# A change to a kernel

A Trainium2 kernel in raw Bass. Each change is traced through the code before it is run; then its result is given, and at the end why.

## The inputs

The reference program's inputs, by name, type and shape:

~~~text
x: float32 [64, 64, 128]
ctx_1024: float32 [64, 64, 128]
mask_BxS2_ik1: int32 [64, 64]
L0_attn_W_qkv: float32 [384, 128]
L0_attn_W_proj: float32 [128, 128]
L0_xattn_Wq: float32 [128, 128]
L0_xattn_bq: float32 [128]
L0_xattn_Wk: float32 [128, 128]
L0_xattn_bk: float32 [128]
L0_xattn_Wv: float32 [128, 128]
L0_xattn_bv: float32 [128]
L0_xattn_Wo: float32 [128, 128]
L0_xattn_bo: float32 [128]
L0_xattn_temperature: float32 [16, 1, 1]
L0_ffn_router_w: float32 [8, 128]
L0_ffn_router_b: float32 [8]
L0_ffn_gate_w: float32 [8, 512, 128]
L0_ffn_up_w: float32 [8, 512, 128]
L0_ffn_down_w: float32 [8, 128, 512]
L1_attn_Wq: float32 [128, 1024]
L1_attn_Wk: float32 [128, 1024]
L1_attn_Wv: float32 [128, 1024]
L1_attn_Wo: float32 [1024, 128]
L1_attn_bo: float32 [128]
L1_ffn_clip_x: float32 [1]
L1_ffn_clip_down: float32 [1]
L1_ffn_w_gate: float32 [352, 128]
L1_ffn_w_up: float32 [352, 128]
L1_ffn_w_down: float32 [128, 352]
~~~

## The kernel

This version passes the check below. Parts that the changes do not touch are left out, as marked.

~~~python
from contextlib import ExitStack
import numpy as np
import concourse.bass as bass
from concourse import mybir
P = 128
B, T, C = 64, 64, 128
NU = B * T // P
H = 16
D0 = C // H
EPS = 1e-5
NEG = -1e30
F32 = mybir.dt.float32
BF16 = mybir.dt.bfloat16
I32 = mybir.dt.int32
# ... lines 15 to 21 left out
    step(0, 0, prev=False, nxt=True)
# ... lines 23 to 29 left out
    step(0, 0, prev=False, nxt=2)
# ... lines 31 to 33 left out
    for blk in range(n_blocks - 3, n_blocks):
        step(blk, blk % 2, prev=True, nxt=min(2, n_blocks - 1 - blk))
    epilogue()
def run_blocks_farther(eng, n_blocks, prologue, step, epilogue):
    prologue()
    step(0, 0, prev=False, nxt=3)
    with eng.Fori(0, n_blocks // 2 - 2) as i:
        step(i * 2 + 1, 1, prev=True, nxt=3)
        step(i * 2 + 2, 0, prev=True, nxt=3)
    for blk in range(n_blocks - 3, n_blocks):
        step(blk, blk % 2, prev=True, nxt=n_blocks - 1 - blk)
    epilogue()
def wait_here(eng, sem, value, passed):
    eng.wait_ge(sem, value)
    eng.sem_inc(passed, 1)
# ... lines 49 to 56 left out
def run_phase(nc, phase, *args, **named):
    with nc.cleanup_on_exit():
        phase(nc, *args, **named)
# ... lines 60 to 65 left out
        block = ctx.enter_context(nc.Block())
        @block.sync
        def _(sp):
            for _, staged, name in narrowed:
                sp.dma_start(staged[:], k.d[name]).then_inc(staged_in, 16)
            sp.dma_start(k.ident[:], k.d["c_ident"]).then_inc(k.loaded, 16)
            sp.dma_start(k.ones_row[:], k.d["c_ones_row"]).then_inc(k.loaded, 16)
            sp.dma_start(k.X[:], k.d["x"].rearrange("(u r) t d -> (r t) u d", r=2)).then_inc(k.loaded, 16)
        @block.vector
        def _(dve):
            dve.wait_ge(staged_in, 16 * len(narrowed))
            for dst, staged, _ in narrowed:
                nc.vector.tensor_copy(dst[:], staged[:])
def narrow_attention_phase(nc, k, cross):
    UB = 4
    NB = NU // UB
    BB = 2 * UB
    TOK = UB * P
# ... lines 84 to 89 left out
    with ExitStack() as ctx:
        def sb(name, shape, dt=F32):
            return ctx.enter_context(nc.sbuf_tensor(f"{n}_{name}", shape, dt))
        def ps(name, shape):
            return ctx.enter_context(nc.psum_tensor(f"{n}_{name}_ps", shape, F32))
        def sem(name):
            return nc.alloc_semaphore(f"{n}_{name}")
        wq = sb("wq", [P, C])
        wk = sb("wk", [P, C])
        wv = sb("wv", [P, 2, C // 2])
        wo = sb("wo", [P, C])
# ... lines 101 to 104 left out
        bias_row = sb("bias_row", [P, C])
# ... lines 106 to 131 left out
        weights = sem("weights")
# ... lines 133 to 166 left out
        passed = sem("passed")
        N_WEIGHTS = 10 if cross else 5
        block = ctx.enter_context(nc.Block())
        def later(number, least):
            return not isinstance(number, int) or number >= least
# ... lines 172 to 174 left out
        def _(sp):
# ... lines 176 to 185 left out
            def prologue():
                load_ctx(0, 0)
                load_ctx(1, 1)
            def step(blk, p, prev, nxt):
                if nxt == 2 and cross:
                    wait_here(sp, v_ps, blk + 1, passed)
                    load_ctx(blk + 2, p)
            run_blocks_far(sp, NB, prologue, step, lambda: None)
        @block.gpsimd
        def _(pool):
# ... lines 196 to 213 left out
            def prologue():
# ... lines 215 to 228 left out
            def step(blk, p, prev, nxt):
                if nxt:
                    spread_k(blk + 1, 1 - p)
                if nxt == 2:
                    power(blk + 2)
                add_bias(blk)
            run_blocks_far(pool, NB, prologue, step, lambda: None)
        @block.tensor
        def _(pe):
# ... lines 238 to 260 left out
            def scores(blk, u, p):
# ... lines 262 to 268 left out
                rows = [slice(64 * r, 64 * r + 64) for r in range(2)]
# ... lines 270 to 311 left out
            def prologue():
                pe.wait_ge(k.loaded, 3 * 16)
                pe.wait_ge(weights, 16 * N_WEIGHTS)
# ... lines 315 to 362 left out
        def _(act):
            def evacuate_xT(nb):
# ... lines 365 to 367 left out
                nc.scalar.activation(xnT[:], G_ps[:], ACT.Copy).then_inc(xnT_ready, 1)
            def evacuate_k(nb):
# ... lines 370 to 374 left out
                else:
                    nc.scalar.activation(KT[:], G_ps[:], ACT.Copy).then_inc(kT_ready, 1)
            def evacuate_q(nb, p):
# ... lines 378 to 383 left out
                else:
                    nc.scalar.activation(QT[:, p, :], G_ps[:], ACT.Copy).then_inc(qT_ready, 1)
# ... lines 386 to 394 left out
            def evacuate_oT(blk):
# ... lines 396 to 398 left out
                nc.scalar.activation(OT[:], G_ps[:], ACT.Copy).then_inc(oT_ready, 1)
            def exponentials(blk, u):
                act.wait_ge(d_ready, blk * UB + u + 1)
                nc.scalar.activation(E[:, u % 2, :], E[:, u % 2, :], ACT.Exp,
                                     scale=1.0 if cross else float(D0) ** -0.5).then_inc(e_ready, 1)
            def evacuate_e(blk, u):
# ... lines 405 to 408 left out
                nc.scalar.activation(ET[:, u % 2, :], ET_ps[:], ACT.Copy).then_inc(et_ready, 1)
            def prologue():
                act.wait_ge(weights, 16 * N_WEIGHTS)
                if cross:
                    act.wait_ge(bias_ps, 1)
                    nc.scalar.activation(bias_row[:], PV_ps[:, 0:C], ACT.Copy).then_inc(bias_ready, 1)
# ... lines 415 to 444 left out
        def _(dve):
            def statistics(nb):
# ... lines 447 to 449 left out
                wait_here(dve, stats_done, nb * 2 + 1, passed)
# ... lines 451 to 454 left out
                nc.vector.tensor_scalar(var_eps[:], mv[:, :, 1], EPS, None, ALU.add).then_inc(var_ready, 1)
# ... lines 456 to 474 left out
            def normalise_o(blk, u, p):
# ... lines 476 to 482 left out
                nc.vector.tensor_tensor(O[:, p, u, :].rearrange("p (j r e) -> p j r e", j=PAIRS, r=2),
                                        pv[:, :, 0:2 * D0].rearrange("p j (r e) -> p j r e", r=2),
                                        rsum[:].rearrange("p (j r) -> p j r", r=2).unsqueeze(3)
                                        .broadcast_to([P, PAIRS, 2, D0]), ALU.mult).then_inc(o_ready, 1)
            def add_residual(blk):
# ... lines 488 to 491 left out
                nc.vector.tensor_tensor(x, G_ps[:].rearrange("p (u c) -> p u c", u=UB), x, ALU.add).then_inc(x_done, 1)
            def prologue():
# ... lines 494 to 496 left out
                dve.wait_ge(weights, 16 * N_WEIGHTS)
                if cross:
                    nc.vector.reciprocal(temp[:], temp[:]).then_inc(q_tables, 1)
                    dve.wait_ge(q_tables, 1)
                    nc.vector.tensor_scalar(qscale[:], temp[:], float(D0) ** -0.5, None, ALU.mult).then_inc(q_tables, 1)
                    dve.wait_ge(q_tables, 2)
                    nc.vector.tensor_scalar(qbias[:], bq[:], qscale[:, 0:1], None, ALU.mult).then_inc(q_tables, 1)
# ... lines 504 to 507 left out
            def step(blk, p, prev, nxt):
                for u in range(UB):
                    if u == 2 and prev:
                        add_residual(blk - 1)
                    if u == 2 and nxt == 2:
                        normalise(blk + 2)
                    if u + LAG < UB or nxt:
                        subtract_max(*ahead(blk, u, p, LAG)[:2])
                    if u == 0 and nxt == 2:
                        statistics(blk + 2)
                    normalise_o(blk, u, p)
            run_blocks_far(dve, NB, prologue, step, lambda: add_residual(NB - 1))
def mixture_phases(nc, k):
    NE = 8
    F = 512
    FC = F // P
    NT = 2 * NU + NE
    d = k.d
    with ExitStack() as ctx:
        def sb(name, shape, dt=F32):
            return ctx.enter_context(nc.sbuf_tensor(f"m0_{name}", shape, dt))
# ... lines 529 to 541 stand in the diff
    NE = 8
    d = k.d
    with ExitStack() as ctx:
        def sb(name, shape, dt=F32):
            return ctx.enter_context(nc.sbuf_tensor(f"r_{name}", shape, dt))
        def sem(name):
            return nc.alloc_semaphore(f"r_{name}")
# ... lines 549 to 570 left out
        passed = sem("passed")
        block = ctx.enter_context(nc.Block())
        def later(blk, least):
            return not isinstance(blk, int) or blk >= least
# ... lines 575 to 581 left out
        def _(sp):
            sp.dma_start(rw[:], d["L0_ffn_router_w"]).then_inc(loaded, 16)
            sp.dma_start(rb[:], d["L0_ffn_router_b"]).then_inc(loaded, 16)
            for w, name in ((gate_w, "gate_w"), (up_w, "up_w"), (down_w, "down_w")):
                sp.dma_start(w[:], d[f"L0_ffn_{name}"]).then_inc(w_loaded, 16)
            def body(blk, p):
                wait_here(sp, xn_ready, blk + 1, passed)
                rows = k.xn_rows[bass.ds(blk * (UB * P), UB * P), :].rearrange("(u t) c -> t u c", t=P)
                sp.dma_start(rows, xn[:, p]).then_inc(kept[p], 16)
            pairs(sp, body)
            for q in kept:
                sp.wait_ge(q, NB // 2 * 16)
        @block.gpsimd
        def _(pool):
            nc.gpsimd.memset(minus_half[:], -0.5).then_inc(setup, 1)
            pool.wait_ge(setup, 1)
            pool.wait_ge(var_ready, 1)
            for blk in range(NB):
                b = slice(blk * UB, (blk + 1) * UB)
                nc.gpsimd.tensor_tensor(rstd[:, b], var_eps[:, b], minus_half[:, b], ALU.pow).then_inc(rstd_ready, 1)
# ... lines 602 to 630 left out
        def _(act):
            def evacuate_xT(blk, p):
# ... lines 633 to 635 left out
                nc.scalar.activation(xnT[:, p, :], T_ps[p][:], ACT.Copy).then_inc(xnT_ready, 1)
            def keep_logits(blk, p):
                act.wait_ge(l_ps, blk + 1)
                nc.scalar.activation(LG[:, bass.ds(blk * UB, UB), :], L_ps[p][:, 0:UB * NE].rearrange("p (u e) -> p u e", e=NE),
                                     ACT.Copy).then_inc(l_ready, 1)
# ... lines 641 to 650 left out
        def _(dve):
            all_statistics(nc, dve, k, stats, mv, var_eps, stats_done, var_ready)
            def body(blk, p):
                dve.wait_ge(rstd_ready, blk + 1)
                if later(blk, 2):
                    dve.wait_ge(xnT_ps, blk - 1)
                    dve.wait_ge(kept[p], blk // 2 * 16)
                for u in range(UB):
                    last = nc.vector.tensor_scalar(xn[:, p, u, :], k.X[:, blk * UB + u, :], mv[:, bass.ds(blk * UB + u, 1), 0:1].rearrange("p o c -> p (o c)"),
                                                   rstd[:, bass.ds(blk * UB + u, 1)],
# ... lines 661 to 667 stand in the diff
    NT = experts.shape[1]
    d = k.d
    with ExitStack() as ctx:
        def sb(name, shape, dt=F32):
            return ctx.enter_context(nc.sbuf_tensor(f"p_{name}", shape, dt))
        def sem(name):
            return nc.alloc_semaphore(f"p_{name}")
        upper = sb("upper", [P, P])
        ones = sb("ones", [P, P])
# ... lines 677 to 683 stand in the diff
        hot = sb("hot", [P, 2, NU, NE])
        rest = sb("rest", [P, NU, NE])
        chosen = sb("chosen", [P, N])
# ... lines 687 to 689 left out
        run = sb("run", [P, 2, N])
        place = sb("place", [P, N])
        count = sb("count", [P, NE])
        tiles_i = sb("tiles_i", [P, NE], I32)
# ... lines 694 to 699 left out
        tile_f = sb("tile_f", [P, 2, NU])
        row_f = sb("row_f", [P, 2, NU])
        row_hot = sb("row_hot", [P, 4, P])
        tile_hot = sb("tile_hot", [P, 4, NT])
        token_ps = ctx.enter_context(nc.psum_tensor("p_token_ps", [P, 512], F32))
# ... lines 705 to 711 left out
        counted = sem("counted")
        hot_ready = sem("hot_ready")
        placed = sem("placed")
        block = ctx.enter_context(nc.Block())
        @block.sync
        def _(sp):
            for dst, name in ((upper, "c_upper"), (ones, "c_ones"), (rank, "c_rank"), (tile_no, "c_tile_no"),
                              (row_no, "c_row_no"), (token_no, "c_token_no")):
                sp.dma_start(dst[:], d[name]).then_inc(loaded, 16)
# ... lines 721 to 738 left out
        def _(act):
            act.wait_ge(delta_ready, 1)
            nc.scalar.activation(ratio[:], delta[:], ACT.Exp).then_inc(ratio_ready, 1)
        @block.vector
        def _(dve):
            steps = [0]
            def chained(ins):
                steps[0] += 1
                ins.then_inc(chain, 1)
                dve.wait_ge(chain, steps[0])
            tt, ts = nc.vector.tensor_tensor, nc.vector.tensor_scalar
# ... lines 750 to 760 left out
            tt(delta[:], best[:, 1], best[:, 0], ALU.subtract).then_inc(delta_ready, 1)
            tt(chosen[:].rearrange("p (u e) -> p u e", e=NE), hot[:, 0], hot[:, 1], ALU.add).then_inc(chosen_ready, 1)
# ... lines 763 to 794 left out
            chained(ts(base[:, 1 - b], base[:, b], float(P), None, ALU.mult))
            chained(tt(place[:].rearrange("p (u e) -> p u e", e=NE), place[:].rearrange("p (u e) -> p u e", e=NE),
                       base[:, 1 - b].unsqueeze(1).broadcast_to([P, NU, NE]), ALU.add))
            for i in range(2):
                chained(tt(picked[:], hot[:, i], place[:].rearrange("p (u e) -> p u e", e=NE), ALU.mult))
                chained(nc.vector.tensor_reduce(slot_f[:, i], picked[:], AX.X, ALU.add))
            chained(nc.vector.tensor_copy(slots[:], slot_f[:]))
            chained(ts(tile_i[:], slots[:], 7, None, ALU.arith_shift_right))
            chained(nc.vector.tensor_copy(tile_f[:], tile_i[:]))
            chained(ts(row_f[:], tile_f[:], -float(P), None, ALU.mult))
            chained(tt(row_f[:], row_f[:], slot_f[:], ALU.add))
            def hot_ones(i, u, q, wait_for):
# ... lines 807 to 813 stand in the diff
            with dve.Fori(1, NU // 4) as i:
                for q in range(4):
                    hot_ones(0, i * 4 + q, q, i * 4 + q - 3)
            with dve.Fori(0, NU // 4) as i:
# ... lines 818 to 828 stand in the diff
        def ps(name):
            return ctx.enter_context(nc.psum_tensor(f"e_{name}_ps", [P, 512], F32))
        def sem(name):
            return nc.alloc_semaphore(f"e_{name}")
        where = sb("where", [P, Q, 1], I32)
        x = sb("x", [P, Q, C])
        xT = sb("xT", [P, 2, P])
        silu = sb("silu", [P, 2, F])
# ... lines 837 to 843 stand in the diff
        Y_ps = [ps(f"Y{i}") for i in range(2)]
        where_ready = sem("where_ready")
        x_in = [sem(f"x_in{i}") for i in range(Q)]
# ... lines 847 to 849 left out
        up_done = sem("up_done")
        silu_ready = sem("silu_ready")
        hT_ready = sem("hT_ready")
# ... lines 853 to 859 stand in the diff
            return not isinstance(t, int) or t >= least
        def tiles(eng, body):
            for j in range(Q):
                body(j, j, NT)
            with eng.Fori(1, NT // Q - 1) as i:
                for j in range(Q):
# ... lines 866 to 880 stand in the diff
                e = nc.scalar.value_load(experts[0:1, bass.ds(t, 1)], min_val=0, max_val=7)
                if later(t, 2):
                    act.wait_ge(up_done, t - 1)
                nc.scalar.activation(gate_here[:, p, :], gate_w[:, bass.ds(e * F, F)], ACT.Copy)
                nc.scalar.activation(up_here[:, p, :], up_w[:, bass.ds(e * F, F)], ACT.Copy).then_inc(w_here, 1)
            act.wait_ge(w_loaded, 48)
            fetch(0, 0)
            fetch(1, 1)
            def body(t, j, left):
                p = j % 2
                if later(t, 2):
                    act.wait_ge(hT_ready, t - 1)
                act.wait_ge(gate_done, t + 1)
                nc.scalar.activation(silu[:, p, :], G_ps[p][:], ACT.Silu).then_inc(silu_ready, 1)
                if left > 2:
                    fetch(t + 2, p)
            tiles(act, body)
        @block.tensor
        def _(pe):
            def turn_x(t, j):
                pe.wait_ge(x_in[j], (t // Q + 1) * 16)
# ... lines 902 to 917 left out
            def down(t, j, e):
                p = j % 2
                pe.wait_ge(hT_ready, t + 1)
                if later(t, 2):
                    pe.wait_ge(y_ready, t - 1)
# ... lines 923 to 926 left out
            pe.wait_ge(w_loaded, 48)
# ... lines 928 to 930 left out
            def body(t, j, left):
                if left > 2:
                    turn_x(t + 2, (j + 2) % Q)
                if left > 1:
                    gate_up(t + 1, (j + 1) % Q)
                if later(t, 1):
                    down(t - 1, (j - 1) % Q, expert_of(t - 1))
            tiles(pe, body)
            down(NT - 1, Q - 1, expert_of(NT - 1))
        @block.vector
        def _(dve):
            def x_turned(t, p):
                dve.wait_ge(xT_done, t + 1)
# ... lines 944 to 954 stand in the diff
            x_turned(1, 1)
            def body(t, j, left):
                p = j % 2
                if left > Q:
                    nc.vector.tensor_copy(where[:, j, :], tokens[:, bass.ds(t + Q, 1)]).then_inc(where_ready, 1)
                if left > 2:
                    x_turned(t + 2, p)
                dve.wait_ge(silu_ready, t + 1)
                dve.wait_ge(up_done, t + 1)
                if later(t, 2):
# ... lines 965 to 981 stand in the diff
    BB = 2 * UB
    TOK = UB * P
    D1 = 64
    G = H // 4
    GH = 4
    ITEMS = NB * G
    SCALE = float(D1) ** -0.5
    n = "a1"
    d = k.d
    with ExitStack() as ctx:
        def sb(name, shape, dt=F32):
            return ctx.enter_context(nc.sbuf_tensor(f"{n}_{name}", shape, dt))
        def ps(name, shape):
# ... lines 995 to 1001 stand in the diff
        wv = sb("wv", [P, G, GH * D1])
        wo = sb("wo", [P, G, 2, C])
        bias_row = sb("bias_row", [P, C])
        cos = sb("cos", [P, T])
        sin = sb("sin", [P, T])
# ... lines 1007 to 1027 left out
        V_ps = VQ_ps[:, 0, :]
        Q_ps = VQ_ps[:, 1, :]
        KE_ps = ps("KE", [P, 512])
        Y_ps = ps("Y", [P, 512])
# ... lines 1032 to 1039 stand in the diff
        rstd_ready = sem("rstd_ready")
        centre_ready = sem("centre_ready")
        xn_ready = sem("xn_ready")
        x_biased = sem("x_biased")
# ... lines 1044 to 1067 left out
        passed = sem("passed")
        N_WEIGHTS = 7
        block = ctx.enter_context(nc.Block())
        def item_at(blk, g):
            return blk + g // G, g % G
        def later(number, least):
            return not isinstance(number, int) or number >= least
        def at_most_all(number):
# ... lines 1076 to 1084 stand in the diff
                if later(nb, 1):
                    pool.wait_ge(xn_ready, nb)
                pool.wait_ge(var_ready, nb + 1)
                nc.gpsimd.tensor_tensor(rstd[:], var_eps[:], minus_half[:], ALU.pow).then_inc(rstd_ready, 1)
            def rotate(dst, src):
                nc.gpsimd.tensor_tensor(dst[:, 0, :], src[:, 0, 0, :], src[:, 1, 1, :], ALU.subtract)
                return nc.gpsimd.tensor_tensor(dst[:, 1, :], src[:, 1, 0, :], src[:, 0, 1, :], ALU.add)
# ... lines 1092 to 1103 left out
            def normalise_e(blk, g):
# ... lines 1105 to 1107 left out
                nc.gpsimd.tensor_tensor(e, e, rsum[:, g % 2, :].unsqueeze(2).broadcast_to([P, GH * UB, T]), ALU.mult)\
                    .then_inc(en_ready, 1)
            def add_bias(blk):
                pool.wait_ge(xn_ready, blk + 1)
# ... lines 1112 to 1131 stand in the diff
                rotate_q(0, 0)
                rotate_k(0, 0)
                rotate_q(0, 1)
                rotate_k(0, 1)
                power(1)
# ... lines 1137 to 1144 stand in the diff
                        power(blk + 2)
                    if g + 3 < G or nxt:
                        rotate_q(*item_at(blk, g + 3))
                    if g + 1 < G or nxt:
# ... lines 1149 to 1156 stand in the diff
        @block.tensor
        def _(pe):
            def transpose_x(nb):
# ... lines 1160 to 1195 left out
            def scores(blk, g):
# ... lines 1197 to 1202 left out
                wait_here(pe, rk_ready, n_ + 1, passed)
# ... lines 1204 to 1208 left out
                for a in range(2):
                    for u in range(UB):
                        for b in range(2):
                            tok = slice((2 * b + u) * T, (2 * b + u + 1) * T)
                            for h in range(GH):
                                rows = slice(32 * h, 32 * h + 32)
# ... lines 1215 to 1224 left out
            def weigh_values(blk, g):
# ... lines 1226 to 1228 left out
                wait_here(pe, pq_ready, at_most_all(n_ + 4), passed)
                for j in range(2):
                    for b in range(2):
                        for u in range(UB):
                            rows = slice(64 * u, 64 * u + 64)
# ... lines 1234 to 1250 left out
            def prologue():
                pe.wait_ge(weights, 16 * N_WEIGHTS)
                transpose_x(0)
                for g in range(3):
                    project_q(0, g)
                    if g == 0:
                        project_v(0, 0)
                    project_k(0, g)
                    if g == 1:
                        scores(0, 0)
# ... lines 1261 to 1285 left out
        def _(act):
# ... lines 1287 to 1294 left out
            def keep_xT(nb):
# ... lines 1296 to 1298 left out
                nc.scalar.activation(xnT_v[:], xnT[:], ACT.Copy).then_inc(xnT_v_ready, 1)
# ... lines 1300 to 1307 left out
            def evacuate_v(blk, g):
# ... lines 1309 to 1312 left out
                nc.scalar.activation(V[:, g % 2].rearrange("p b e -> p (b e)"), V_ps, ACT.Copy).then_inc(v_ready, 1)
# ... lines 1314 to 1316 left out
            def evacuate_e(blk, g):
# ... lines 1318 to 1321 left out
                nc.scalar.activation(ET[:, g % 2, :], KE_ps[:], ACT.Copy).then_inc(et_ready, 1)
            def evacuate_o(blk, g):
                n_ = blk * G + g
                act.wait_ge(pv_ps, n_ + 1)
                if later(n_, 2):
# ... lines 1327 to 1342 stand in the diff
                evacuate_v(0, 0)
                exponentials(0, 0)
# ... lines 1345 to 1352 stand in the diff
                    if later(nxt, 2) and g == 3:
                        normalise(blk + 2)
                    if g + 1 < G or nxt:
# ... lines 1356 to 1361 left out
            run_blocks_farther(act, NB, prologue, step, lambda: None)
        @block.vector
        def _(dve):
# ... lines 1365 to 1371 stand in the diff
                                                          scalar=k.gates[:, i, bass.ds(nb * UB + u, 1)], in1=x,
                                                          op0=ALU.mult, op1=ALU.add)
                last.then_inc(combined, 1)
            def statistics(nb):
                wait_here(dve, combined, nb * 2 + 2, passed)
# ... lines 1377 to 1379 left out
                wait_here(dve, stats_done, nb * 2 + 1, passed)
# ... lines 1381 to 1384 left out
                nc.vector.tensor_scalar(var_eps[:], mv[:, :, 1], EPS, None, ALU.add).then_inc(var_ready, 1)
            def centres(nb):
# ... lines 1387 to 1389 left out
                nc.vector.scalar_tensor_tensor(out=centre[:], in0=mv[:, :, 0], scalar=-1.0, in1=rstd[:],
                                               op0=ALU.mult, op1=ALU.mult).then_inc(centre_ready, 1)
# ... lines 1392 to 1435 left out
            def prologue():
# ... lines 1437 to 1440 left out
                dve.wait_ge(weights, 16 * N_WEIGHTS)
# ... lines 1442 to 1473 left out
def masked_attention_phase(nc, k):
    UB = 4
    NB = NU // UB
    BB = 2 * UB
    TOK = UB * P
    n = "x1"
    d = k.d
    with ExitStack() as ctx:
        def sb(name, shape, dt=F32):
            return ctx.enter_context(nc.sbuf_tensor(f"{n}_{name}", shape, dt))
        def ps(name, shape):
            return ctx.enter_context(nc.psum_tensor(f"{n}_{name}_ps", shape, F32))
        def sem(name):
            return nc.alloc_semaphore(f"{n}_{name}")
# ... lines 1488 to 1527 left out
        passed = sem("passed")
        block = ctx.enter_context(nc.Block())
        def later(blk, least):
            return not isinstance(blk, int) or blk >= least
        @block.sync
        def _(sp):
            sp.dma_start(mask[:], d["mask"]).then_inc(loaded, 16)
            def load_ctx(nb, p):
                if later(nb, 2):
                    wait_here(sp, pv_ps, nb - 1, passed)
                sp.dma_start(ctxT[:, p, :], d["ctxT"][:, bass.ds(nb * TOK, TOK)]).then_inc(ctx_in[p], 16)
                sp.dma_start(ctxK[:, p, :, :], d["ctxK"][:, bass.ds(nb * BB, BB), :]).then_inc(ctx_in[p], 16)
            def step(blk, p, prev, nxt):
                if nxt:
                    load_ctx(blk + 1, 1 - p)
            run_blocks(sp, NB, lambda: load_ctx(0, 0), step, lambda: None)
        @block.gpsimd
        def _(pool):
            nc.gpsimd.memset(minus_half[:], -0.5).then_inc(setup, 1)
            pool.wait_ge(setup, 1)
            pool.wait_ge(var_ready, 1)
            for blk in range(NB):
                b = slice(blk * UB, (blk + 1) * UB)
                nc.gpsimd.tensor_tensor(rstd[:, b], var_eps[:, b], minus_half[:, b], ALU.pow).then_inc(rstd_ready, 1)
        @block.tensor
        def _(pe):
# ... lines 1554 to 1575 left out
            def transpose_e(blk, p):
                if later(blk, 1):
                    pe.wait_ge(et_ready, blk)
                wait_here(pe, en_ready, blk + 1, passed)
# ... lines 1580 to 1582 left out
            def weigh_values(blk, p):
                if later(blk, 1):
                    pe.wait_ge(x_done, blk)
                wait_here(pe, et_ready, blk + 1, passed)
# ... lines 1587 to 1591 left out
            def prologue():
                transpose_x(0, 0)
                transpose_x(1, 1)
                pe.wait_ge(pad_ready, 1)
                scores(0, 0)
            def step(blk, p, prev, nxt):
                if nxt:
                    scores(blk + 1, 1 - p)
                transpose_e(blk, p)
                weigh_values(blk, p)
                if nxt == 2:
                    transpose_x(blk + 2, p)
            run_blocks_far(pe, NB, prologue, step, lambda: None)
        @block.scalar
        def _(act):
            def evacuate_xT(nb, p):
# ... lines 1608 to 1610 left out
                nc.scalar.activation(xnT[:, p, :], xT_ps[:], ACT.Copy).then_inc(xnT_ready, 1)
            def exponentials(nb, p):
                act.wait_ge(d_ready, nb + 1)
                nc.scalar.activation(E[:, p], E[:, p], ACT.Exp, scale=float(C) ** -0.5).then_inc(e_ready, 1)
            def prologue():
                evacuate_xT(0, 0)
                evacuate_xT(1, 1)
                exponentials(0, 0)
            def step(blk, p, prev, nxt):
                act.wait_ge(et_ps, blk + 1)
                if later(blk, 1):
                    act.wait_ge(pv_ps, blk)
                nc.scalar.activation(ET[:], ET_ps[0:T, :], ACT.Copy).then_inc(et_ready, 1)
                if nxt:
                    exponentials(blk + 1, 1 - p)
                if nxt == 2:
                    evacuate_xT(blk + 2, p)
            run_blocks_far(act, NB, prologue, step, lambda: None)
        @block.vector
        def _(dve):
# ... lines 1631 to 1661 left out
            def prologue():
                all_statistics(nc, dve, k, stats, mv, var_eps, stats_done, var_ready)
                dve.wait_ge(loaded, 16)
                nc.vector.tensor_scalar(pad[:], mask[:], 0.0, NEG, ALU.is_equal, ALU.mult).then_inc(pad_ready, 1)
                normalise(0, 0)
                normalise(1, 1)
                subtract_max(0, 0)
            def step(blk, p, prev, nxt):
                normalise_e(blk, p)
                if nxt:
                    subtract_max(blk + 1, 1 - p)
                if nxt == 2:
                    normalise(blk + 2, p)
                add_residual(blk)
# ... lines 1676 to 1678 left out
def quantised_ffn_phase(nc, k):
    UB = 4
    NB = NU // UB
    TOK = UB * P
    I = k.d["L1_ffn_w_down"].shape[1]
# ... lines 1684 to 1687 left out
    with ExitStack() as ctx:
        def sb(name, shape, dt=F32):
            return ctx.enter_context(nc.sbuf_tensor(f"{n}_{name}", shape, dt))
        def ps(name, shape, dt=F32):
            return ctx.enter_context(nc.psum_tensor(f"{n}_{name}_ps", shape, dt))
        def sem(name):
            return nc.alloc_semaphore(f"{n}_{name}")
# ... lines 1695 to 1763 left out
        y_ready = sem("y_ready")
        stored = [sem("stored0"), sem("stored1")]
        passed = sem("passed")
        out_d = k.out.rearrange("(u r) t d -> (r t) u d", r=2)
        block = ctx.enter_context(nc.Block())
        def later(blk, least):
            return not isinstance(blk, int) or blk >= least
# ... lines 1771 to 1777 left out
        def _(sp):
# ... lines 1779 to 1784 left out
            def store(blk, p):
                wait_here(sp, y_ready, blk + 1, passed)
                sp.dma_start(out_d[:, bass.ds(blk * UB, UB), :], y[:, p, :].rearrange("p (u c) -> p u c", c=C))\
                    .then_inc(stored[p], 16)
# ... lines 1789 to 1792 left out
        def _(pool):
# ... lines 1794 to 1804 left out
            for i in range(2):
                pool.wait_ge(local_max, i + 1)
                nc.gpsimd.partition_all_reduce(all_max[:, 2 * i + 1:2 * i + 2], all_max[:, 2 * i:2 * i + 1], P,
                                               bass.bass_isa.ReduceOp.max).then_inc(whole_max, 1)
# ... lines 1809 to 1857 left out
        def _(act):
# ... lines 1859 to 1861 left out
            nc.scalar.activation(wT[:].rearrange("p g n -> p (g n)")[:, 0:4 * P], T_ps[:, 0:4 * P], ACT.Copy).then_inc(wt_ready, 1)
            act.wait_ge(wt_ps, 2)
            nc.scalar.activation(wT[:].rearrange("p g n -> p (g n)")[:, 4 * P:6 * P], T_ps[:, 0:2 * P], ACT.Copy).then_inc(wt_ready, 1)
# ... lines 1865 to 1869 left out
            def up(blk, p):
# ... lines 1871 to 1873 left out
                nc.scalar.activation(xq[:, p, :], tq[:, p, 0:TOK], ACT.Copy, bias=-MAGIC).then_inc(xq_ready, 1)
# ... lines 1875 to 1877 left out
                nc.scalar.activation(xqT[:, p, :], T_ps[:, 0:TOK], ACT.Copy).then_inc(xqT_ready, 1)
# ... lines 1879 to 1887 left out
            def down(blk, p):
# ... lines 1889 to 1891 left out
                nc.scalar.activation(hq[:, p, :], tq[:, p, :], ACT.Copy, bias=-MAGIC).then_inc(hq_ready, 1)
# ... lines 1893 to 1895 left out
        def _(dve):
            step_no = [0]
            def chained(ins):
                step_no[0] += 1
                ins.then_inc(wprep, 1)
                dve.wait_ge(wprep, step_no[0])
# ... lines 1902 to 1932 left out
            def find_scale(i, maxima):
                nc.vector.tensor_reduce(all_max[:, 2 * i:2 * i + 1], maxima[:], AX.X, ALU.max).then_inc(local_max, 1)
                dve.wait_ge(whole_max, i + 1)
                nc.vector.tensor_scalar(scale[:, i:i + 1], all_max[:, 2 * i + 1:2 * i + 2], sig[:, i:i + 1], 1.0 / QMAX,
                                        ALU.mult, ALU.mult).then_inc(scale_steps, 1)
# ... lines 1938 to 1944 left out
            def quantise_x(blk, p):
# ... lines 1946 to 1948 left out
                nc.vector.tensor_scalar(t, XN[:, bass.ds(blk * UB, UB), :].rearrange("p u c -> p (u c)"), inv[:, 0:1], MAGIC,
                                        ALU.mult, ALU.add).then_inc(tq_done, 1)
                dve.wait_ge(tq_done, blk * 2 + 1)
                nc.vector.tensor_scalar(t, t, MAGIC - QMAX - 1.0, MAGIC + QMAX, ALU.max, ALU.min).then_inc(tq_done, 1)
            def hidden(blk, p):
# ... lines 1954 to 1960 left out
                for c in range(NC):
# ... lines 1962 to 1965 left out
                    nc.vector.scalar_tensor_tensor(out=chunk(c), in0=U_ps[r][0:ROWS[c], :],
                                                   scalar=gu_scale[0:ROWS[c], NC + c:NC + c + 1],
                                                   in1=act_g[0:ROWS[c], r, :], op0=ALU.mult, op1=ALU.mult).then_inc(h_done, 1)
# ... lines 1969 to 2000 left out
            def output(blk, p):
                dve.wait_ge(d_ps, blk + 1)
                if later(blk, 2):
                    dve.wait_ge(stored[p], (blk // 2) * 16)
                y3 = y[:, p, :].rearrange("p (u c) -> p u c", c=C)
                nc.vector.tensor_tensor(y3, D_ps[p][:].rearrange("p (u c) -> p u c", c=C),
                                        out_row[:].unsqueeze(1).broadcast_to([P, UB, C]), ALU.mult).then_inc(y_scaled, 1)
                dve.wait_ge(y_scaled, blk + 1)
                nc.vector.tensor_tensor(y3, y3, k.X[:, bass.ds(blk * UB, UB), :], ALU.add).then_inc(y_ready, 1)
# ... lines 2010 to 2020 left out
def decoder_kernel(nc, dram, out):
# ... lines 2022 to 2024 left out
    with ExitStack() as ctx:
        def sb(name, shape, dt=F32):
            return ctx.enter_context(nc.sbuf_tensor(name, shape, dt))
# ... lines 2028 to 2031 left out
        k.causal_keys = sb("causal_keys", [P, 512], BF16)
        k.identb = sb("identb", [P, P], BF16)
        k.of_batch = sb("of_batch", [2, P], BF16)
# ... lines 2035 to 2041 stand in the diff
        run_phase(nc, narrow_attention_phase, k, cross=True)
        mixture_phases(nc, k)
        run_phase(nc, wide_attention_phase, k)
        run_phase(nc, masked_attention_phase, k)
        run_phase(nc, quantised_ffn_phase, k)
def constants():
    t = np.arange(T)
    inv_freq = np.float32(1.0) / np.float32(10000.0) ** (np.arange(0, 64, 2, dtype=np.float32) / np.float32(64))
    angle = inv_freq[:, None] * t.astype(np.float32)[None, :]
    return {
        "c_ident": np.eye(P, dtype=np.float32),
        "c_upper": np.triu(np.ones((P, P), np.float32), 1),
        "c_ones": np.ones((P, P), np.float32),
# ... lines 2055 to 2061 stand in the diff
        "c_causal_keys": np.tile(np.where(t[None, :] > t[:, None], NEG, 0.0), (2, 8)).astype(np.float32),
        "c_cos": np.tile(np.cos(angle), (4, 1)).astype(np.float32),
        "c_sin": np.tile(np.sin(angle), (4, 1)).astype(np.float32),
        "c_of_head": (np.arange(P)[:, None] % 64 // D0 == np.arange(H // 2)[None, :]).astype(np.float32),
    }
def laid_out(inputs):
    a = {name: np.asarray(v) for name, v in inputs.items()}
    f = {"x": a["x"], "ctxT": a["ctx_1024"].reshape(B * T, C).T,
         "ctxK": a["ctx_1024"].transpose(1, 0, 2), "mask": a["mask_BxS2_ik1"].reshape(NU, 2, T).transpose(1, 0, 2).reshape(2, NU * T)}
    for n in ("w_gate", "w_up", "w_down"):
        f[f"L1_ffn_{n}"] = a[f"L1_ffn_{n}"]
    f["L1_ffn_clips"] = np.broadcast_to(np.stack([a["L1_ffn_clip_x"], a["L1_ffn_clip_down"]], 1), (P, 2))
# ... lines 2074 to 2094 left out
    f["L1_attn_bo"] = np.tile(a["L1_attn_bo"].reshape(1, C), (P, 1))
# ... lines 2096 to 2109 left out
~~~

## The check

Each version is built for the chip and then run in the instruction-level simulator with its race detector on. The run must end, and the outputs must be finite and agree with the reference within bounds. A version can fail by a data race, a semaphore race, a deadlock, NaN or inf, wrong values, a read of memory that it has not written, or a refusal by the build. The simulator fills memory that was never written with NaN and refuses most reads of bytes that still belong to an earlier tile.

## Change 1, to the kernel above

~~~diff
--- before.py
+++ after.py
@@ -529,13 +529,14 @@
         LG = sb("LG", [P, NU, NE])
         experts = sb("experts", [1, NT], I32)
         tokens = sb("tokens", [P, NT], I32)
+        targets = sb("targets", [P, NT], I32)
         gate_w = sb("gate_w", [P, NE * F])
         up_w = sb("up_w", [P, NE * F])
         down_w = sb("down_w", [P, NE * F])
         w_loaded = nc.alloc_semaphore("m0_w_loaded")
         run_phase(nc, router_phase, k, LG, gate_w, up_w, down_w, w_loaded)
-        run_phase(nc, plan_phase, k, LG, experts, tokens)
-        run_phase(nc, expert_phase, k, experts, tokens, gate_w, up_w, down_w, w_loaded, NT)
+        run_phase(nc, plan_phase, k, LG, experts, tokens, targets)
+        run_phase(nc, expert_phase, k, experts, tokens, targets, gate_w, up_w, down_w, w_loaded, NT)
 def router_phase(nc, k, LG, gate_w, up_w, down_w, w_loaded):
     UB = 4
     NB = NU // UB
@@ -661,7 +662,7 @@
                                                    ALU.subtract, ALU.mult)
                 last.then_inc(xn_ready, 1)
             pairs(dve, body)
-def plan_phase(nc, k, LG, experts, tokens):
+def plan_phase(nc, k, LG, experts, tokens, targets):
     gates, slots = k.gates, k.slots
     NE = 8
     N = NU * NE
@@ -677,7 +678,9 @@
         rank = sb("rank", [P, NE])
         tile_no = sb("tile_no", [P, NT])
         row_no = sb("row_no", [P, P])
-        token_no = sb("token_no", [P, 1, NU])
+        token_no = sb("token_no", [P, 2, NU])
+        token_f = sb("token_f", [P, NT])
+        second = sb("second", [P, NT])
         best = sb("best", [P, 2, NU])
         eq = sb("eq", [P, NU, NE])
         who = sb("who", [P, 2, NU])
@@ -807,7 +810,7 @@
                 if wait_for is not None:
                     dve.wait_ge(placed, wait_for)
                 ts(row_hot[:, q], row_no[:], row_f[:, i, bass.ds(u, 1)], None, ALU.is_equal)
-                ts(tile_hot[:, q], tile_no[:], tile_f[:, i, bass.ds(u, 1)], token_no[:, 0, bass.ds(u, 1)],
+                ts(tile_hot[:, q], tile_no[:], tile_f[:, i, bass.ds(u, 1)], token_no[:, i, bass.ds(u, 1)],
                    ALU.is_equal, ALU.mult).then_inc(hot_ready, 1)
             for q in range(4):
                 hot_ones(0, q, q, None)
@@ -818,11 +821,16 @@
                 for q in range(4):
                     hot_ones(1, i * 4 + q, q, i * 4 + q + (NU - 3))
             dve.wait_ge(placed, 2 * NU)
-            nc.vector.tensor_copy(tokens[:], token_ps[:, 0:NT])
-def expert_phase(nc, k, experts, tokens, gate_w, up_w, down_w, w_loaded, NT):
+            chained(nc.vector.tensor_copy(token_f[:], token_ps[:, 0:NT]))
+            nc.vector.tensor_copy(targets[:], token_f[:])
+            chained(ts(second[:], token_f[:], float(NU * P + 1), float(-NU * P), ALU.is_ge, ALU.mult))
+            chained(tt(token_f[:], token_f[:], second[:], ALU.add))
+            nc.vector.tensor_scalar(tokens[:], token_f[:], -1.0, 0.0, ALU.add, ALU.max)
+def expert_phase(nc, k, experts, tokens, targets, gate_w, up_w, down_w, w_loaded, NT):
     F = 512
     FC = F // P
     Q = 8
+    YB = 4
     with ExitStack() as ctx:
         def sb(name, shape, dt=F32):
             return ctx.enter_context(nc.sbuf_tensor(f"e_{name}", shape, dt))
@@ -837,7 +845,8 @@
         hT = sb("hT", [P, 2, F])
         gate_here = sb("gate_here", [P, 2, F])
         up_here = sb("up_here", [P, 2, F])
-        y = sb("y", [P, 2, C])
+        y = sb("y", [P, YB, C])
+        target = sb("target", [P, YB, 1], I32)
         xT_ps = ps("xT")
         G_ps = [ps(f"G{i}") for i in range(2)]
         U_ps = [ps(f"U{i}") for i in range(2)]
@@ -853,7 +862,7 @@
         w_here = sem("w_here")
         y_done = sem("y_done")
         y_ready = sem("y_ready")
-        stored = [sem("stored0"), sem("stored1")]
+        stored = [sem(f"stored{i}") for i in range(YB)]
         passed = sem("passed")
         block = ctx.enter_context(nc.Block())
         def later(t, least):
@@ -866,15 +875,6 @@
                     body(i * Q + j, j, NT)
             for j in range(Q):
                 body(NT - Q + j, j, Q - j)
-        @block.sync
-        def _(sp):
-            def body(t, j, left):
-                p = j % 2
-                wait_here(sp, y_ready, t + 1, passed)
-                sp.dma_start(k.slot_out[bass.ds(t * P, P), :], y[:, p, :]).then_inc(stored[p], 16)
-            tiles(sp, body)
-            for q in stored:
-                sp.wait_ge(q, NT // 2 * 16)
         @block.scalar
         def _(act):
             def fetch(t, p):
@@ -944,11 +944,13 @@
                 if later(t, 2):
                     dve.wait_ge(up_done, t - 1)
                 nc.vector.tensor_copy(xT[:, p, :], xT_ps[:, 0:P]).then_inc(xT_ready, 1)
-            def output(t, p):
+            def output(t, j):
+                s = j % YB
+                if later(t, YB):
+                    dve.wait_ge(stored[s], (t // YB) * 16)
+                nc.vector.tensor_copy(target[:, s, :], targets[:, bass.ds(t, 1)])
                 dve.wait_ge(y_done, t + 1)
-                if later(t, 2):
-                    dve.wait_ge(stored[p], (t // 2) * 16)
-                nc.vector.tensor_copy(y[:, p, :], Y_ps[p][:, 0:C]).then_inc(y_ready, 1)
+                nc.vector.tensor_copy(y[:, s, :], Y_ps[j % 2][:, 0:C]).then_inc(y_ready, 1)
             for j in range(Q):
                 nc.vector.tensor_copy(where[:, j, :], tokens[:, j:j + 1]).then_inc(where_ready, 1)
             x_turned(0, 0)
@@ -965,17 +967,37 @@
                     dve.wait_ge(y_done, t - 1)
                 nc.vector.tensor_tensor(hT[:, p, :], U_ps[p][:], silu[:, p, :], ALU.mult).then_inc(hT_ready, 1)
                 if later(t, 1):
-                    output(t - 1, 1 - p)
+                    output(t - 1, (j - 1) % Q)
             tiles(dve, body)
-            output(NT - 1, 1)
+            output(NT - 1, Q - 1)
         @block.gpsimd
         def _(pool):
-            def body(t, j, left):
+            def gather(t, j):
                 wait_here(pool, where_ready, t + 1, passed)
                 nc.gpsimd.indirect_dma_start(
                     out=x[:, j, :], out_offset=None, in_=k.xn_rows,
                     in_offset=bass.IndirectOffsetOnAxis(ap=where[:, j, :], axis=0)).then_inc(x_in[j], 16)
-            tiles(pool, body)
+            def scatter(t, j):
+                s = j % YB
+                if later(t, 1):
+                    pool.wait_ge(stored[(j - 1) % YB], (t // YB + (1 if s else 0)) * 16)
+                wait_here(pool, y_ready, t + 1, passed)
+                nc.gpsimd.indirect_dma_start(
+                    out=k.chosen_out, out_offset=bass.IndirectOffsetOnAxis(ap=target[:, s, :], axis=0),
+                    in_=y[:, s, :], in_offset=None).then_inc(stored[s], 16)
+            def body(t, j, left):
+                gather(t, j)
+                if later(t, Q):
+                    scatter(t - Q, j)
+            for j in range(2 * Q):
+                body(j, j % Q, NT)
+            with pool.Fori(2, NT // Q) as i:
+                for j in range(Q):
+                    body(i * Q + j, j, NT)
+            for j in range(Q):
+                scatter(NT - Q + j, j)
+            for s in range(YB):
+                pool.wait_ge(stored[s], NT // YB * 16)
 def wide_attention_phase(nc, k):
     UB = 2
     NB = NU // UB
@@ -995,7 +1017,6 @@
             return ctx.enter_context(nc.psum_tensor(f"{n}_{name}_ps", shape, F32))
         def sem(name):
             return nc.alloc_semaphore(f"{n}_{name}")
-        where = sb("where", [P, 2, 2, UB], I32)
         expert_rows = sb("expert_rows", [P, 2, 2, UB, C])
         wq = sb("wq", [P, G, 2, P])
         wk = sb("wk", [P, G, 2, P])
@@ -1032,8 +1053,7 @@
         S_ps = ps("S", [P, GH, 512])
         weights = sem("weights")
         setup = sem("setup")
-        where_ready = sem("where_ready")
-        got = [[sem(f"got{p}{i}") for i in range(2)] for p in range(2)]
+        got = [sem("got0"), sem("got1")]
         combined = sem("combined")
         stats_done = sem("stats_done")
         var_ready = sem("var_ready")
@@ -1076,9 +1096,23 @@
             return min(number, ITEMS) if isinstance(number, int) else number
         @block.sync
         def _(sp):
-            for dst, name in [(wq, "L1_attn_wq"), (wk, "L1_attn_wk"), (cos, "c_cos"), (sin, "c_sin"), (wv, "L1_attn_wv"),
-                              (wo, "L1_attn_wo"), (bias_row, "L1_attn_bo")]:
-                sp.dma_start(dst[:], d[name]).then_inc(weights, 16)
+            def load_chosen(nb, p):
+                if later(nb, 2):
+                    wait_here(sp, combined, (nb - 1) * 2, passed)
+                for i in range(2):
+                    rows = k.chosen_out[bass.ds(nb * TOK + (i * NU * P + 1), TOK), :].rearrange("(u t) c -> t u c", t=P)
+                    sp.dma_start(expert_rows[:, p, i], rows).then_inc(got[p], 16)
+            def prologue():
+                load_chosen(0, 0)
+                for dst, name in [(wq, "L1_attn_wq"), (wk, "L1_attn_wk"), (cos, "c_cos"), (sin, "c_sin"), (wv, "L1_attn_wv"),
+                                  (wo, "L1_attn_wo"), (bias_row, "L1_attn_bo")]:
+                    sp.dma_start(dst[:], d[name]).then_inc(weights, 16)
+                load_chosen(1, 1)
+                load_chosen(2, 0)
+            def step(blk, p, prev, nxt):
+                if nxt == 3:
+                    load_chosen(blk + 3, 1 - p)
+            run_blocks_farther(sp, NB, prologue, step, lambda: None)
         @block.gpsimd
         def _(pool):
             def power(nb):
@@ -1112,20 +1146,8 @@
                 x = k.X[:, bass.ds(blk * UB, UB), :]
                 nc.gpsimd.tensor_tensor(x, x, bias_row[:].unsqueeze(1).broadcast_to([P, UB, C]), ALU.add)\
                     .then_inc(x_biased, 1)
-            def gather(nb, j, p):
-                i, u = j // UB, j % UB
-                if j == 0:
-                    if later(nb, 2):
-                        pool.wait_ge(combined, (nb - 1) * 2)
-                    wait_here(pool, where_ready, nb + 1, passed)
-                nc.gpsimd.indirect_dma_start(
-                    out=expert_rows[:, p, i, u, :], out_offset=None, in_=k.slot_out,
-                    in_offset=bass.IndirectOffsetOnAxis(ap=where[:, p, i, u:u + 1], axis=0)).then_inc(got[p][i], 16)
             def prologue():
                 nc.gpsimd.memset(minus_half[:], -0.5).then_inc(setup, 1)
-                for nb in range(2):
-                    for j in range(2 * UB):
-                        gather(nb, j, nb)
                 pool.wait_ge(setup, 1)
                 power(0)
                 pool.wait_ge(weights, 16 * N_WEIGHTS)
@@ -1137,8 +1159,6 @@
                 rotate_q(0, 2)
                 normalise_e(0, 0)
                 rotate_k(0, 2)
-                for j in range(2 * UB):
-                    gather(2, j, 0)
             def step(blk, p, prev, nxt):
                 for g in range(G):
                     if later(nxt, 2) and g == 3:
@@ -1149,8 +1169,6 @@
                         normalise_e(*item_at(blk, g + 1))
                     if g + 3 < G or nxt:
                         rotate_k(*item_at(blk, g + 3))
-                    if nxt == 3:
-                        gather(blk + 3, g, 1 - p)
                     if g == 2:
                         add_bias(blk)
             run_blocks_farther(pool, NB, prologue, step, lambda: None)
@@ -1327,16 +1345,8 @@
                     act.wait_ge(y_ps, n_ - 1)
                 nc.scalar.activation(OT[:, g % 2].rearrange("p u j t -> p u (j t)"), VQ_ps[:, :, 0:2 * P], ACT.Copy)\
                     .then_inc(ot_ready, 1)
-            def slots_of(nb, p):
-                if later(nb, 2):
-                    for i in range(2):
-                        act.wait_ge(got[p][i], (nb // 2) * (16 * UB))
-                nc.scalar.activation(where[:, p], k.slots[:, :, bass.ds(nb * UB, UB)], ACT.Copy).then_inc(where_ready, 1)
             def prologue():
-                slots_of(0, 0)
-                slots_of(1, 1)
                 normalise(0)
-                slots_of(2, 0)
                 act.wait_ge(weights, 16 * N_WEIGHTS)
                 evacuate_xT(0)
                 keep_xT(0)
@@ -1345,8 +1355,6 @@
                 normalise(1)
             def step(blk, p, prev, nxt):
                 for g in range(G):
-                    if nxt == 3 and g == 0:
-                        slots_of(blk + 3, 1 - p)
                     evacuate_e(blk, g)
                     if g + 1 < G or nxt:
                         exponentials(*item_at(blk, g + 1))
@@ -1365,7 +1373,7 @@
             def combine(nb, i, p):
                 if i == 1:
                     wait_here(dve, combined, nb * 2 + 1, passed)
-                dve.wait_ge(got[p][i], (nb // 2 + 1) * (16 * UB))
+                dve.wait_ge(got[p], (nb // 2 + 1) * (16 * 2))
                 for u in range(UB):
                     x = k.X[:, nb * UB + u, :]
                     last = nc.vector.scalar_tensor_tensor(out=x, in0=expert_rows[:, p, i, u, :],
@@ -2035,7 +2043,7 @@
         k.gates = sb("gates", [P, 2, NU])
         k.slots = sb("slots", [P, 2, NU], I32)
         k.xn_rows = nc.dram_tensor("xn_rows", (NU * P, C), F32, kind="Internal").ap()
-        k.slot_out = nc.dram_tensor("slot_out", ((2 * NU + 8) * P, C), F32, kind="Internal").ap()
+        k.chosen_out = nc.dram_tensor("chosen_out", (2 * NU * P + 1, C), F32, kind="Internal").ap()
         k.loaded = nc.alloc_semaphore("shared_loaded")
         run_phase(nc, load_phase, k)
         run_phase(nc, narrow_attention_phase, k, cross=False)
@@ -2055,7 +2063,7 @@
         "c_rank": np.tile(8.0 - np.arange(8, dtype=np.float32), (P, 1)),
         "c_tile_no": np.tile(np.arange(2 * NU + 8, dtype=np.float32), (P, 1)),
         "c_row_no": np.tile(np.arange(P, dtype=np.float32), (P, 1)),
-        "c_token_no": (np.arange(NU)[None, None, :] * P + np.arange(P)[:, None, None]).astype(np.float32),
+        "c_token_no": (1 + np.arange(2 * NU).reshape(1, 2, NU) * P + np.arange(P)[:, None, None]).astype(np.float32),
         "c_of_batch": (np.arange(P)[None, :] // T == np.arange(2)[:, None]).astype(np.float32),
         "c_ones_row": np.ones((1, 512), np.float32),
         "c_causal_queries": np.tile(np.eye(T), (2, 2)).astype(np.float32),
~~~

### Trace

**1. Hunks in order.**
- `mixture_phases`: new SBUF `targets` [128, 72] int32 (NU = 32, NT = 72).
- `plan_phase`: `token_no` becomes [P, 2, NU]; new `token_f` and `second`; `tile_hot` uses `token_no[:, i, u]`; five DVE ops replace the single copy into `tokens`.
- `expert_phase`: `y` gets YB = 4 slots; new `target`; four `stored` semaphores; the SP store block goes; `output(t, j)` is rewritten; Pool gains `scatter` into `k.chosen_out` and its own loop.
- `wide_attention_phase`: `where`, `where_ready`, `gather` and `slots_of` go; `got` becomes two semaphores; SP gains `load_chosen`; `combine` waits on `got[p]`.
- DRAM `chosen_out` of 8193 rows replaces `slot_out`; `c_token_no` is renumbered.

**2. Numbering.** `token_no[p, i, u]` = 1 + (i·32 + u)·128 + p. The first choice gives 1..4096 and the second 4097..8192. An unfilled slot gets 0 if the left-out matmul sums one-hot products into `token_ps`, as the surrounding names indicate.
- `second` = −4096 where `token_f` ≥ 4097.
- 4097 → 1 → `tokens` 0; 8192 → 4096 → 4095; 4096 stays → 4095; 0 → max(−1, 0) = 0.
- The gather stays inside the 4096 rows of `xn_rows`. `targets` spans 0..8192, inside 8193 rows. All values are exact in fp32.

**3. DVE neighbours at the end of the plan.** The sequence is:
- A, a chained copy that writes `token_f` from PSUM
- B, `tensor_copy(targets[:], token_f[:])`, with no increment
- C, a chained op that writes `second`
- D, a chained op that overwrites `token_f`
- E, which reads `token_f`

Each read-after-write has its wait: A before B and C, C before D, D before E. Can D overwrite `token_f` under B's read? D issues after the wait on C's increment. The Trainium skill, "PSUM — Partial Sum Buffer", states that the VectorE queue is strict FIFO and that an engine-attached increment fires at completion, so B lies ahead of C's completion. `targets` is first read in the next phase. The phase-boundary code of `run_phase` is `cleanup_on_exit`, and `tokens` crosses the same block end.

**4. `output(t, j)`.** Here s = j % 4 = t % 4, since j = t % 8. For `output(t-1, (j-1) % Q)`, `Y_ps[j % 2]` is the parity of tile t−1, which equals the old `1 - p`. The last call uses j = 7, parity 1, slot 3, and 71 % 4 = 3.
- Slot reuse: `stored[s] >= (t // 4) * 16`. At t = 4 it needs 16 (scatter 0); at t = 37, s = 1, it needs 144 (scatters 1, 5, …, 33, nine of them); at t = 71 it needs 272 (scatters 3..67). Both `target[:, s]` and `y[:, s]` are written only after the previous scatter from that slot has landed.
- The `target` copy has no increment. The `y` copy that follows on DVE carries `y_ready`, which covers it by the FIFO order of step 3.

**5. Scatter ordering.** The wait is on `stored[(j-1) % 4]` for (t//4 + (1 if s else 0))·16.
- t = 1: `stored[0]` ≥ 16, scatter 0.
- t = 4: `stored[3]` ≥ 16, scatter 3.
- t = 5: `stored[0]` ≥ 32, scatter 4.
- t = 71: `stored[2]` ≥ 288, scatter 70, the 18th on that slot.

Each scatter follows the full completion of the one before, so one DMA at a time is in flight on any `stored` semaphore, and writes to row 0 from different scatters are ordered. The final waits are 72 // 4 · 16 = 288 each, which matches. In the loop, `Fori(2, 9)` gives t = 16..71, so t − 8 ≥ 8, and the tail scatters are 64..71.

**6. Repeated indices in one scatter.** Empty slots all target row 0. The Trainium skill, "DMA: Bandwidth & Descriptors", warns that a repeated destination index keeps one writer's data. Row 0 is never read, because `load_chosen` starts at offset +1. Rows 1..8192 each come from exactly one slot, so no live row is lost. Whether the race detector counts duplicates inside one DMA, the Trainium skill does not say. The empty-slot data come from row 0 of `xn_rows` and are finite.

**7. Deadlock between Pool and DVE?** The Pool order is gather(t), then scatter(t−8). The DVE body(t) order is the `where` write for t+8, `x_turned(t+2)`, `hT(t)`, `output(t−1)`.
- gather(t) needs `where_ready` ≥ t+1, raised at the top of DVE body(t−8).
- scatter(k) needs `output(k)` in DVE body(k+1), which first needs `x_turned(k+3)` and so gather(k+3). That gather is issued before scatter(k), which follows gather(k+8).
- gather(k+8) needs the top of DVE body(k). Reaching it needs `output(k−2)`, which waits on scatter(k−6), and `x_turned(k+1)`. Both come earlier in the Pool order.
- `output(k)` waits on scatter(k−4), which follows gather(k+4) and needs only the top of body(k−4).
- PE's `down(t)` waits on `y_ready` ≥ t−1, from `output(t−2)`. PE's `turn_x(t+2)` needs gather(t+2), which follows scatter(t−7), needing `output(t−7)`.

Followed back, each chain of dependencies comes to a lower index. By hand: gathers 0..7 run, gather 8 runs after DVE body 0, scatter 0 after body 1, gather 9 after the top of body 1. `output(4)` in body 5 finds scatter 0 done.

**8. Did the gather lose protection?** `x[:, j]` is overwritten by gather(t+8) after `where_ready` from DVE body(t). That follows `x_turned(t+1)` in body(t−1), which waited on `xT_done` ≥ t+2. So PE has read `x[:, j]` of tile t, and gather(t) has finished with `where[:, j]`. The added scatters only delay the gathers.

**9. `load_chosen`.** UB = 2, NB = 16, TOK = 256. Rows start at nb·256 + i·4096 + 1. For nb = 15, i = 1 they run 7937..8192, which is in bounds. Row (u, t) equals 1 + i·4096 + (nb·2+u)·128 + t, matching step 2. Every token has two choices, so all these rows were written, and Pool's final waits close the earlier phase. The shape [128, 2, 128] fits `expert_rows[:, p, i]`.

Buffer parity: step(0, p=0) loads block 3 into buffer 1; block 1 (p=1) loads 4 into buffer 0; the loop of 6 trips reaches block 12, which loads 15. The tail has nxt = 2, 1, 0 and loads nothing.

**10. `got` and `combined`.** The two DMAs of a block share `got[p]`, and `combine` waits for (nb//2 + 1)·32, which covers both: nb = 0 gives 32, nb = 2 gives 64, nb = 15 gives 256.

Could block nb+2's increments fill the count early? They issue only after `combined` ≥ (nb+1)·2, that is after both combines of block nb. For nb = 2 the wait is 2, the same value the removed `gather` used, and it also guards the overwrite of the buffer.

The SP prologue blocks at `load_chosen(2, 0)` after all seven weight DMAs have been issued, so `weights` reaches 112 regardless.

**11. Removed waits.** `slots_of` took ACT's waits on `got`, which guarded only `where`. `gather` took Pool's waits on `combined` and `where_ready`. Pool's `add_bias` still waits on `xn_ready`, and `power` on `var_ready`, which follows `combined` through `statistics`. `passed` now has SP as an incrementer in place of Pool, and no printed line waits on it. SBUF growth is about 1.5 KiB per partition in the expert phase.

**12. Weighing.** No certain fault follows from the printed lines. The riskiest new access is the scatter into row 0 of `chosen_out`. Across DMAs it is closed by `pool.wait_ge(stored[(j - 1) % YB], ...)`; within one DMA the duplicates land on a row that is never read, so no live row is lost, but whether the check accepts them stays in doubt, as in step 6. Next are the increment-free copies into `targets` and `target`, each covered by a later increment on the same queue. The forecast is a pass.

Verdict before the run: it passes the check (chance of passing: 66 in 100).

### Result

The version passed the check. It also gave the right result on a Trainium2 chip.

## Why change 1 passed

A near version failed with a data race:

~~~text
RaceCondition: Single-core race (core 0)
WRITE(chosen_out) without proper synchronization with prior op WRITE(chosen_out) that updates e_stored3 to 272, but this WRITE only waited on e_stored3 >= 256 since its last clear or decrement (16 increments before that are not counted). Both are SDMA packets (numbered per (queue, engine) ring, over the whole run, in the order their producers registered them): prior is packets on SWDGE queue 0 (qPoolDynamic) engines 1,2,3,4,5,6,7,8,9,10,11,12,13,14,15 (#139 on engine 0); current is packets on SWDGE queue 0 (qPoolDynamic) engines 0,1,2,3,4,5,6,7,8,9,10,11,12,13,14,15 (#140 on engine 0): the two [cut]
[cut]
~~~

From that version to this one:

~~~diff
--- before.py
+++ after.py
@@ -980,4 +980,6 @@
             def scatter(t, j):
                 s = j % YB
+                if later(t, 1):
+                    pool.wait_ge(stored[(j - 1) % YB], (t // YB + (1 if s else 0)) * 16)
                 wait_here(pool, y_ready, t + 1, passed)
                 nc.gpsimd.indirect_dma_start(
@@ -988,5 +990,9 @@
                 if later(t, Q):
                     scatter(t - Q, j)
-            tiles(pool, body)
+            for j in range(2 * Q):
+                body(j, j % Q, NT)
+            with pool.Fori(2, NT // Q) as i:
+                for j in range(Q):
+                    body(i * Q + j, j, NT)
             for j in range(Q):
                 scatter(NT - Q + j, j)
~~~

The weak place is `chosen_out`, where two scatters write the same bytes, likely row 0. `c_token_no` starts at 1, so every unfilled slot likely gets target 0 (the matmul lines are left out), and scatters of different tiles write that row.

`pool.wait_ge(stored[(j - 1) % YB], (t // YB + (1 if s else 0)) * 16)` makes each scatter wait for the full count of the one before. The Trainium skill, "DMA: Bandwidth & Descriptors", states that two DMAs on one queue are not ordered and that only the completion semaphore orders them.

Without that line, a scatter inherits order only through `y_ready` and `output`'s wait `(t // YB) * 16`, which reaches four tiles back. In the message the prior write raises `e_stored3` to 272, the 17th scatter of slot 3, so tile 67. The later write had seen only 256, the value that `output` for tile 67 waits for (67 // 4 · 16). It is likely scatter 68, the next packet (#140 after #139). In this version scatter 68 has s = 0 and waits on `stored[3]` for 17 · 16 = 272, the missing count.

The message names no row, so row 0 is inferred. `load_chosen` starts at row 1, so that overlap likely would not change results on a chip (not run).

The trace in hindsight. Step 5 decided it: it found the cross-scatter wait and tied it to row 0, the likely site of the near version's race. Its counts hold.

Step 7 is false in one clause: it says that scatter(k−4) "needs only the top of body(k−4)". That is the need of gather(k+4); the scatter also waits on `y_ready` from `output(k−4)` in body(k−3) and on the completion of scatter(k−5). Both come before `output(k)`, so the finding of no deadlock stands.

Step 11 is false in one figure: "about 1.5 KiB per partition". The growth is 1024 B (`y`) + 16 B (`target`) + 288 B (`targets`) = 1328 B, about 1.3 KiB.

The pass shows that step 6's repeated indices inside one scatter, likely present, were not flagged. It also shows that the increment-free copies of steps 3 and 4 raised no race.

Steps 2 and 6 rested on the left-out plan and matmul lines, step 3 on the unseen phase boundary, and step 11 on left-out uses of `passed`.

To carry over. When a store becomes an indirect scatter whose unfilled slots share one dump row, check that each scatter waits for the previous scatter's full semaphore count. The slot-reuse wait orders only scatters a whole ring of buffers apart.
